# A change to a kernel

A Trainium2 kernel in Tile for eight cores. Each change is traced through the code before it is run; then its result is given, and at the end why.

## The inputs

From the reference program:

~~~python
kernel_name = 'mk_seq_postln_d2_jaxref_r8_1ee4e5'
~~~

The reference program's inputs, by name, type and shape, before any split over the cores:

~~~text
L0_attn_x: bfloat16 [4, 1024, 128]
L0_attn_W0: bfloat16 [256, 128]
L0_attn_b0: bfloat16 [256]
L0_attn_W1: bfloat16 [256, 128]
L0_attn_b1: bfloat16 [256]
L0_ffn_wg: bfloat16 [8, 128]
L0_ffn_w1: bfloat16 [8, 256, 128]
L0_ffn_w3: bfloat16 [8, 256, 128]
L0_ffn_w2: bfloat16 [8, 128, 256]
L1_attn_Wq: bfloat16 [128, 512]
L1_attn_Wk: bfloat16 [128, 64]
L1_attn_Wv: bfloat16 [128, 64]
L1_attn_Wo: bfloat16 [256, 128]
L1_ffn_gate_w: bfloat16 [8, 128]
L1_ffn_gate_b: bfloat16 [8]
L1_ffn_w1: bfloat16 [8, 128, 256]
L1_ffn_b1: bfloat16 [8, 256]
L1_ffn_w2: bfloat16 [8, 256, 128]
L1_ffn_b2: bfloat16 [8, 128]
~~~

## The kernel

This version passes the check below. Parts that the changes do not touch are left out, as marked.

~~~python
import numpy as np
import concourse.bass as bass
from concourse import mybir
LIMIT = 70.0 * 70.0 * 32.0
BF = mybir.dt.bfloat16
F32 = mybir.dt.float32
AF = mybir.ActivationFunctionType
ALU = mybir.AluOpType
AX = mybir.AxisListType
def input_shard_spec():
    return {"L0_attn_x": (("core_a", "core_b"), None, None)}
def _tables():
    import ml_dtypes
    bf = ml_dtypes.bfloat16
    ident = np.eye(128, dtype=np.float32)
    inv = 1.0 / 10000.0 ** (np.arange(0, 8, 2, dtype=np.float32) / 8.0)
    pos = np.arange(1024, dtype=np.float32)
    fr = pos[:, None] * inv[None, :]
    cos = np.cos(np.concatenate([fr, fr], -1)).astype(np.float32) - 1.0
    sin = np.sin(np.concatenate([fr, fr], -1)).astype(np.float32)
    sgn = np.array([-1.0] * 4 + [1.0] * 4, np.float32)
    c8 = cos.T
    s8 = (sin * sgn[None, :]).T
    perm = (np.arange(2)[:, None, None] * 256 + np.arange(128)[None, None, :] * 2 + np.arange(2)[None, :, None]).reshape(-1)
    tab = np.zeros((128, 2, 512), np.float32)
    for half in range(2):
        p = half * 512 + perm
        tab[:64, half] = np.tile(c8[:, p], (8, 1))
        tab[64:, half] = np.tile(s8[:, p], (8, 1))
    ktab = np.zeros((32, 2, 512), np.float32)
    for half in range(2):
        p = half * 512 + perm
        ktab[:16, half] = np.tile(c8[:, p], (2, 1))
        ktab[16:, half] = np.tile(s8[:, p], (2, 1))
    selq = np.zeros((128, 2, 128), np.float32)
    for h in range(8):
        for i in range(8):
            selq[h * 8 + i, h // 4, (h % 4) * 32 + i] = 1
            selq[64 + h * 8 + i, h // 4, (h % 4) * 32 + i] = 1
    selk = np.zeros((128, 2, 128), np.float32)
    for g in range(2):
        for i in range(8):
            for r in range(4):
                selk[g * 8 + i, g, r * 32 + i] = 1
                selk[16 + g * 8 + i, g, r * 32 + i] = 1
    const = np.concatenate(
        [ident, selq.reshape(128, 256), selk.reshape(128, 256)], 1
    ).astype(bf)
    wsel = np.zeros((128, 8, 128), np.float32)
# ... lines 50 to 54 left out
    const = np.concatenate([const, wsel.reshape(128, 1024).astype(bf), hsel.astype(bf)], 1)
    return const, tab, ktab
def kernel(tc, ins, outs):
    nc = tc.nc
# ... lines 59 to 63 left out
    with (
        tc.sbuf_pool(name="w", bufs=1) as W,
        tc.sbuf_pool(name="work", bufs=2) as K,
        tc.tile_pool(name="dr", bufs=1, space=bass.MemoryType.DRAM) as DR,
        tc.manual_schedule(),
    ):
        ones = W.tile([128, 512], BF, name="ones")
        nc.vector.memset(ones[:, 0:256], 1.0)
        nc.vector.memset(ones[:, 256:512], 1.0)
        xT = W.tile([128, 4, 256], BF, name="xT")
        const = W.tile([128, 1716], BF, name="const")
        identb = W.tile([128, 128], BF, name="identb")
        W01 = [W.tile([128, 2, 128], BF, name=f"W01_{l}") for l in range(2)]
        brow = [W.tile([2, 128], BF, name=f"brow{l}") for l in range(2)]
        xd = ins["L0_attn_x"]
        x_in = W.tile([128, 2, 128], BF, name="x_in")
        xT0 = W.tile([128, 256], BF, name="xT0")
# ... lines 81 to 95 left out
        selq = const[:, 128:384].rearrange("p (g c) -> p g c", g=2)
        selk = const[:, 384:640].rearrange("p (g c) -> p g c", g=2)
        wsel = const[0:8, 640:1664].rearrange("p (e c) -> p e c", e=8)
        mhalf = W.tile([128, 4], F32, name="mhalf")
        nc.vector.memset(mhalf[:], -0.5)
        w1T = W.tile([128, 8, 256], BF, name="w1T")
        w3T = W.tile([128, 8, 256], BF, name="w3T")
        w2T = W.tile([128, 2, 8, 128], BF, name="w2T")
        wgn = W.tile([16, 128], BF, name="wgn")
# ... lines 105 to 110 left out
        Wq = W.tile([128, 512], BF, name="Wq")
        Wk = W.tile([128, 64], BF, name="Wk")
        Wv = W.tile([128, 64], BF, name="Wv")
        Wo = W.tile([128, 2, 128], BF, name="Wo")
        nc.sync.dma_start(out=Wq[:], in_=ins["L1_attn_Wq"][:, :])
        nc.sync.dma_start(out=Wk[:], in_=ins["L1_attn_Wk"][:, :])
        nc.sync.dma_start(out=Wv[:], in_=ins["L1_attn_Wv"][:, :])
        nc.sync.dma_start(out=Wo[:], in_=ins["L1_attn_Wo"].rearrange("(g p) o -> p g o", p=128))
        tab = W.tile([128, 512], F32, name="tab")
        ktab = W.tile([32, 2, 512], F32, name="ktab")
        m1 = W.tile([128, 8, 256], BF, name="m1")
        m2 = W.tile([128, 8, 2, 128], BF, name="m2")
        b1n = W.tile([8, 256], BF, name="b1n")
        b2n = W.tile([8, 128], BF, name="b2n")
        gbn = W.tile([1, 8], BF, name="gbn")
# ... lines 126 to 130 left out
        epsc = W.tile([128, 1], F32, name="epsc")
        nc.vector.memset(epsc[:], 1e-5)
        def ln_act(mr):
            mv, rs = mr
            ve = K.tile([128, 2], F32, tag="lnve", bufs=4)
            nc.scalar.activation(ve[:], mv[:, :, 1], AF.Ln, bias=epsc[:])
            nc.scalar.activation(rs[:], ve[:], AF.Exp, scale=-0.5)
        def ln_stats(s_ps, on_act=False, later=False):
            mv = K.tile([128, 2, 2], F32, tag="lnmv", bufs=4)
            st = K.tile([128, 2, 6], F32, tag="lnst", bufs=4)
# ... lines 141 to 144 left out
            rs = K.tile([128, 2], F32, tag="lnrs", bufs=4)
            if on_act:
                ln_act((mv, rs))
            elif not later:
                ve = K.tile([128, 2], F32, tag="lnve", bufs=4)
                nc.vector.tensor_scalar(ve[:], mv[:, :, 1], 1e-5, None, op0=ALU.add)
                nc.gpsimd.tensor_tensor(rs[:], ve[:], mhalf[:, 0:2], op=ALU.pow)
            return mv, rs
        def ln_norm_v(s_ps, xs2, mr):
            mv, rs = mr
            for k in range(2):
                nc.vector.tensor_scalar(xs2[k], s_ps[:, k, :], mv[:, k, 0:1], rs[:, k : k + 1], op0=ALU.subtract, op1=ALU.mult)
        def ln_norm_a(s_ps, xs2, mr):
            mv, rs = mr
            nb = K.tile([128, 2], F32, tag="lnnb", bufs=4)
            nc.vector.scalar_tensor_tensor(nb[:], mv[:, :, 0], -1.0, rs[:], op0=ALU.mult, op1=ALU.mult)
            for k in range(2):
                nc.scalar.activation(xs2[k], s_ps[:, k, :], AF.Identity, bias=nb[:, k : k + 1], scale=rs[:, k : k + 1])
        def warm(P, n, cols=512):
            wt = P.tile([128, cols], F32, tag="b", name="wt")
            for _ in range(n):
                nc.tensor.matmul(wt[:], lhsT=ones[:, 0:128], rhs=ones[:, 0:cols], start=True, stop=True)
        x1 = [W.tile([128, 128], F32, name=f"x1_{j}") for j in range(4)]
        x1T = W.tile([128, 512], BF, name="x1T")
        x2p = [W.tile([128, 2, 128], F32, name=f"x2_{a}") for a in range(2)]
        x2 = [x2p[j // 2][:, j % 2, :] for j in range(4)]
        x2T = W.tile([128, 512], BF, name="x2T")
        x3p = [W.tile([128, 2, 128], F32, name=f"x3_{a}") for a in range(2)]
        x3 = [x3p[j // 2][:, j % 2, :] for j in range(4)]
        x3T = W.tile([128, 512], BF, name="x3T")
        x2all = W.tile([128, 8, 512], BF, name="x2all")
        yall = [W.tile([128, 8, 256], BF, name="yall0")]
        yall1 = W.tile([128, 8, 2, 128], BF, name="yall1")
        qT = [W.tile([128, 512], BF, name=f"qT{g}") for g in range(2)]
        kT = [[W.tile([128, 512], BF, name=f"kT{g}{hh}") for hh in range(2)] for g in range(2)]
        V = [W.tile([128, 4, 64], BF, name=f"V{hh}") for hh in range(2)]
        gT = [W.tile([128, 512], F32, name=f"gT{g}") for g in range(2)]
        oT = [[W.tile([128, 256], BF, name=f"oT{g}{a}") for a in range(2)] for g in range(2)]
        with tc.psum_pool(name="ps1", bufs=6, reuse_waits="tile") as P, tc.sbuf_pool(name="k1", bufs=2) as K1:
            W01T = [W.tile([128, 2, 128], BF, name=f"W01T{l}") for l in range(2)]
            bia = [W.tile([128, 2], F32, name=f"bia{l}") for l in range(2)]
            bneg = [W.tile([128, 2], F32, name=f"bneg{l}") for l in range(2)]
            bhalf = [W.tile([128, 2], F32, name=f"bhalf{l}") for l in range(2)]
            def wpose(l):
                tp = P.tile([128, 256], BF, tag="b")
                for g in range(2):
                    nc.tensor.transpose(tp[:, g * 128 : (g + 1) * 128], W01[l][:, g, :], ident)
                (nc.vector.tensor_copy if l else nc.scalar.copy)(W01T[l][:].rearrange("p g e -> p (g e)"), tp[:])
            def bpose(l):
                tpb = P.tile([128, 2], BF, tag="b")
                nc.tensor.transpose(tpb[:], brow[l][:], ident[0:2, 0:2])
                nc.vector.tensor_copy(bia[l][:], tpb[:])
                nc.vector.tensor_scalar(bneg[l][:], bia[l][:], -1.0, None, op0=ALU.mult)
                nc.vector.tensor_scalar(bhalf[l][:], bia[l][:], 0.5, None, op0=ALU.add)
            warm(P, 7, 256)
            wpose(0)
            tp = P.tile([128, 256], BF, tag="b")
# ... lines 202 to 205 left out
            CH = 256
            h1T = [W.tile([128, CH], BF, name=f"h1T{c}") for c in range(4)]
            h2q = [W.tile([128, 2, CH], F32, name=f"h2q{a}") for a in range(2)]
            sT = [W.tile([128, CH], F32, name=f"sT{a}") for a in range(2)]
            identf = W.tile([128, 128], F32, name="identf")
            ga, gps, gth, gbb = {}, {}, {}, {}
            nc.gpsimd.tensor_copy(identf[:], ident)
            def h2c(c):
                return h2q[c % 2][:, c // 2, :]
            def g_mm(c, l):
                rhs = (xT0[:] if c == 0 else xT[:, c, :]) if l == 0 else h1T[c][:]
                ps, th = {}, {}
                for g in (1, 0):
                    ps[g] = P.tile([128, CH], F32, tag="b", name=f"ps{g}")
                    nc.tensor.matmul(ps[g][:], lhsT=W01T[l][:, g, :], rhs=rhs, start=True, stop=True)
                for g in (1, 0):
                    th[g] = K1.tile([128, CH], F32, tag=f"sg{g}", bufs=4, name=f"th{g}")
                    nc.scalar.activation(th[g][:], ps[g][:], AF.Sigmoid, bias=bia[l][:, g : g + 1])
                a = K1.tile([128, CH], F32, tag="aa", bufs=3)
                if l == 0 or c >= 2:
                    nc.scalar.activation(a[:], ps[0][:], AF.Sigmoid, bias=bneg[l][:, 0:1], scale=-1.0)
                ga[c, l], gps[c, l], gth[c, l] = a, ps, th
            def g_gate(c, l, last=False):
                ps, th = gps[c, l], gth[c, l]
                gg = K1.tile([128, CH], F32, tag="gg", bufs=2)
                nc.vector.scalar_tensor_tensor(gg[:], ps[1][:], bhalf[l][:, 1:2], th[1][:], op0=ALU.add, op1=ALU.max)
                bb = K1.tile([128, CH], F32, tag="bb", bufs=3)
                if l == 1 and c < 2:
                    nc.gpsimd.tensor_scalar(ga[c, l][:], th[0][:], -1.0, 1.0, op0=ALU.mult, op1=ALU.add)
                (nc.vector if last else nc.gpsimd).tensor_tensor(bb[:], gg[:], th[0][:], op=ALU.mult)
                gbb[c, l] = bb
            def g_scan(c, l):
                if l == 0:
                    dst = h1T[c][:]
                    init = 0.5 if c == 0 else h1T[c - 1][:, CH - 1 : CH]
                else:
                    dst = h2c(c)
                    init = 0.5 if c == 0 else h2c(c - 1)[:, CH - 1 : CH]
                nc.vector.tensor_tensor_scan(dst, ga[c, l][:], gbb[c, l][:], init, op0=ALU.mult, op1=ALU.add)
            xh = xT[:].rearrange("p (h a) t -> p a h t", a=2)
            def own_sum(a, eng):
                half = half_g if eng is nc.gpsimd else half_v
                eng.tensor_tensor(
                    sT[a][:],
                    h2q[a][:, bass.ds(half, 1), :].rearrange("p o t -> p (o t)"),
                    xh[:, a, bass.ds(half, 1), :].rearrange("p o t -> p (o t)"),
                    op=ALU.add,
                )
            wgT = W.tile([128, 16], F32, name="wgT")
            wg9 = W.tile([128, 10], F32, name="wg9")
            wgb = W.tile([128, 16], BF, name="wgb")
            wsum = W.tile([128, 16], F32, name="wsum")
            b1T = W.tile([128, 2, 8], F32, name="b1T")
# ... lines 259 to 279 left out
            tpw = P.tile([128, 16], BF, tag="b")
# ... lines 281 to 291 left out
            s_ab = [P.tile([128, n, 128], F32, tag="acc", bufs=2, name=f"s_ab{n}") for n in (3, 1)]
            def sabj(j):
                return s_ab[j // 3][:, j % 3, :]
            def stats4(row, a, on_act):
                mv = K.tile([128, 2, 2], F32, tag="lnmv", bufs=4)
                st = K.tile([128, 2, 6], F32, tag="lnst", bufs=4)
# ... lines 298 to 301 left out
                rs = K.tile([128, 2], F32, tag="lnrs", bufs=4)
                if on_act:
                    ln_act((mv, rs))
                else:
                    ve = K.tile([128, 2], F32, tag="lnve", bufs=4)
                    nc.vector.tensor_scalar(ve[:], mv[:, :, 1], 1e-5, None, op0=ALU.add)
                    nc.gpsimd.tensor_tensor(rs[:], ve[:], mhalf[:, 0:2], op=ALU.pow)
                return mv, rs
            def norm4(row, dst, mrs_, at=1):
                nb = K.tile([128, 1], F32, tag="lnnb", bufs=4)
                for j in range(4):
                    mv, rs = mrs_[j // 2]
                    m_, r_ = mv[:, j % 2, 0:1], rs[:, j % 2 : j % 2 + 1]
                    if j == at:
                        mv3, rs3 = mrs_[1]
                        nc.vector.scalar_tensor_tensor(nb[:], mv3[:, 1, 0:1], -1.0, rs3[:, 1:2], op0=ALU.mult, op1=ALU.mult)
                    if j < 3:
                        nc.vector.tensor_scalar(dst[j], row(j), m_, r_, op0=ALU.subtract, op1=ALU.mult)
                    else:
                        nc.scalar.activation(dst[j], row(j), AF.Identity, bias=nb[:], scale=r_)
            lg = P.tile([128, 4, 10], F32, tag="b")
            def rows(a):
                sv = sT[a][:].rearrange("p (t j) -> p j t", j=2)
                for j in range(2):
                    nc.tensor.transpose(sabj(2 * a + j), sv[:, j, :], identf[:])
                for j in range(2):
                    nc.tensor.matmul(lg[:, 2 * a + j, :], lhsT=sv[:, j, :], rhs=wg9[:], start=True, stop=True)
            rows(0)
            tsum = P.tile([128, 16], F32, tag="b")
# ... lines 331 to 342 left out
            l8 = K.tile(B8, F32, tag="l8")
            mW = K.tile(B8, F32, tag="mW")
            nc.vector.tensor_tensor(mW[:], lg[:, :, 8:9].to_broadcast(B8), wsum[:, 0:8].unsqueeze(1).to_broadcast(B8), op=ALU.mult)
            nc.vector.tensor_tensor(l8[:], lg[:, :, 0:8], mW[:], op=ALU.subtract)
            s8 = K.tile(B8, F32, tag="s8")
            for j in range(4):
                nc.vector.max(s8[:, j, :], l8[:, j, :])
            norm4(sabj, [t[:] for t in x1], mrs)
            sm = K.tile([128, 4], F32, tag="sm")
            nc.vector.tensor_tensor(sm[:], s8[:, :, 0], s8[:, :, 1], op=ALU.add)
            dd = K.tile(B8, F32, tag="dd")
            nc.vector.scalar_tensor_tensor(dd[:], sm[:].unsqueeze(2).to_broadcast(B8), -0.5, l8[:], op0=ALU.mult, op1=ALU.add)
            kp = K.tile(B8, F32, tag="kp")
            nc.vector.tensor_tensor(kp[:], l8[:], s8[:, :, 1:2].to_broadcast(B8), op=ALU.is_ge)
            dr = K.tile(B8, F32, tag="dr")
            for a in range(2):
                nc.vector.tensor_tensor(dr[:, 2 * a : 2 * a + 2], dd[:, 2 * a : 2 * a + 2], mrs[a][1][:].unsqueeze(2).to_broadcast([128, 2, 8]), op=ALU.mult)
            for hj in range(2):
                tp = P.tile([128, 256], F32, tag="b")
                for j in range(2):
                    nc.tensor.transpose(tp[:, j * 128 : (j + 1) * 128], x1[2 * hj + j][:], identf[:])
                if hj:
                    warm(P, 2, 256)
                cs = slice(256 * hj, 256 * hj + 256)
                nc.scalar.copy(x1T[:, cs], tp[:])
            sgd = K.tile(B8, F32, tag="sgd")
            nc.scalar.activation(sgd[:], dr[:], AF.Tanh)
            acc = [P.tile([128, n, 128], F32, tag="acc", bufs=2, name=f"acc{n}") for n in (3, 1)]
            def accj(j):
                return acc[j // 3][:, j % 3, :]
            x1h = W.tile([128, 512], BF, name="x1h")
            x1l = W.tile([128, 512], BF, name="x1l")
# ... lines 375 to 378 left out
            def resid1(xs_, start):
                for a, sl in ((0, slice(0, 384)), (1, slice(384, 512))):
                    nc.tensor.matmul(acc[a][:].rearrange("p j h -> p (j h)"), lhsT=ident, rhs=xs_[:, sl], start=start, stop=False, skip_group_check=True)
            xw = [W.tile([128, 512], BF, name=f"xw{e}") for e in range(8)]
            sls, acts = {}, {}
            def m_p1(e, i):
                p1 = P.tile([128, 512], F32, tag="b")
                nc.tensor.matmul(p1[:], lhsT=w1T[:, e, i * 128 : (i + 1) * 128], rhs=x1T[:], start=True, stop=True)
                sl = K1.tile([128, 512], BF, tag="sl", bufs=8)
                nc.scalar.activation(sl[:], p1[:], AF.Silu)
                sls[e, i] = sl
            def m_p3(e, i):
                if i == 0:
                    acts[e] = K1.tile([128, 2, 512], BF, tag="act", bufs=4, name=f"act{e}")
                p3 = P.tile([128, 512], F32, tag="b")
                nc.tensor.matmul(p3[:], lhsT=w3T[:, e, i * 128 : (i + 1) * 128], rhs=xw[e][:], start=True, stop=True)
                nc.vector.tensor_tensor(acts[e][:, i, :], p3[:], sls[e, i][:], op=ALU.mult)
            def m_y(e):
                for j in range(4):
                    for i in range(2):
                        nc.tensor.matmul(
                            accj(j),
                            lhsT=acts[e][:, i, j * 128 : (j + 1) * 128],
                            rhs=w2T[:, i, e, :],
                            start=False,
                            stop=(e == 7 and i == 1),
                            skip_group_check=True,
                        )
            def scale_x(e):
                bc = P.tile([128, 512], F32, tag="b")
                nc.tensor.matmul(bc[:], lhsT=wsel[:, e, :], rhs=w1e[:], start=True, stop=True)
                if e != 1:
                    nc.vector.tensor_tensor(xw[e][:], bc[:], x1T[:], op=ALU.mult)
                else:
                    bcs = K.tile([128, 512], BF, tag="bcs", bufs=1)
                    nc.scalar.copy(bcs[:], bc[:])
                    nc.gpsimd.tensor_tensor(xw[e][:], bcs[:], x1T[:], op=ALU.mult)
            wbs = {}
            wdr = DR.tile([8, 512], BF, name="wdr")
            def load_w():
                nc.sync.dma_start(out=wdr[:, :], in_=w1e[:])
                for lo, hi, q in ((3, 5, nc.sync), (5, 8, nc.sync)):
                    wb = W.tile([128, hi - lo, 512], BF, name=f"wb{lo}")
                    q.dma_start(out=wb[:], in_=wdr[lo:hi, :].partition_broadcast(128))
                    for e in range(lo, hi):
                        wbs[e] = wb[:, e - lo, :]
            def scale_p(e):
                (nc.vector if e == 3 else nc.gpsimd).tensor_tensor(xw[e][:], wbs[e], x1T[:], op=ALU.mult)
            m_p1(0, 0)
            m_p1(0, 1)
            sgh = K.tile([128, 4, 8], F32, tag="sgh")
            nc.vector.tensor_scalar(sgh[:], sgd[:], 0.5, 0.5, op0=ALU.mult, op1=ALU.add)
            web = K.tile([128, 4, 8], BF, tag="web")
            nc.vector.tensor_tensor(web[:], sgh[:], kp[:], op=ALU.mult)
            wtp = P.tile([8, 512], BF, tag="b")
# ... lines 434 to 437 left out
            w1e = K.tile([8, 512], BF, tag="weT")
# ... lines 439 to 465 left out
            nc.gpsimd.dma_start(out=tab[:], in_=tab_d[:, bass.ds(half_g, 1), :].rearrange("p h t -> p (h t)"))
            nc.gpsimd.dma_start(out=ktab[:, 0], in_=ktab_d[:, bass.ds(half_g, 1), :].rearrange("p h t -> p (h t)"))
            nc.gpsimd.dma_start(out=ktab[:, 1], in_=ktab_d[:, bass.ds(other_g, 1), :].rearrange("p h t -> p (h t)"))
            wuv = W.tile([128, 2, 8, 8], BF, name="wuv")
            wq8 = Wq[:, 0:256].rearrange("p (h d) -> p h d", d=32)
            nc.gpsimd.tensor_copy(wuv[:, 0], wq8[:, :, 0:8])
            nc.gpsimd.tensor_copy(wuv[:, 1, :, 0:4], wq8[:, :, 4:8])
            nc.gpsimd.tensor_copy(wuv[:, 1, :, 4:8], wq8[:, :, 0:4])
            kuvw = W.tile([128, 2, 2, 8], BF, name="kuvw")
# ... lines 475 to 478 left out
            wkr = W.tile([128, 2, 4, 32], BF, name="wkr")
# ... lines 480 to 484 left out
            for hj in range(2):
                tp = P.tile([128, 256], F32, tag="b")
                for j in range(2):
                    nc.tensor.transpose(tp[:, j * 128 : (j + 1) * 128], x2[2 * hj + j], identf[:])
                (nc.scalar.copy if hj else nc.vector.tensor_copy)(x2T[:, 256 * hj : 256 * hj + 256], tp[:])
            with tc.collective(replica_groups=[list(range(8))], shared_outs=[x2all[:]], sems=1) as cc:
                (recv,) = cc.sems
                inc = cc.remote_dma_broadcast_einops(x2all[:], x2T[:], remote_sem=recv, repeat="R p f -> S p R f")
                cc.wait_inc(recv, inc, acquire=[x2all[:]])
            x2h = [W.tile([128, 2, 128], BF, name=f"x2h{a}") for a in range(2)]
            x2l = [W.tile([128, 2, 128], BF, name=f"x2l{a}") for a in range(2)]
            for a in range(2):
                nc.gpsimd.tensor_copy(x2h[a][:], x2p[a][:])
                nc.gpsimd.tensor_tensor(x2l[a][:], x2p[a][:], x2h[a][:], op=ALU.subtract)
            kuc = K.tile([32, 512], BF, tag="kuc")
            uvc = K.tile([128, 512], BF, tag="uvc")
            a_, b_ = slice(0, 256), slice(256, 512)
            kw, uw = kuvw[:].rearrange("p a h i -> p (a h i)"), wuv[:].rearrange("p a h i -> p (a h i)")
            def half_mm(w, rows_, cs):
                t = P.tile([rows_, 256], F32, tag="b", name="hm")
                nc.tensor.matmul(t[:], lhsT=w, rhs=x2T[:, cs], start=True, stop=True)
                return t
            kua = half_mm(kw, 32, a_)
            uva = half_mm(uw, 128, a_)
            nc.vector.tensor_tensor(kuc[:, a_], kua[:], ktab[:, 0, a_], op=ALU.mult)
            nc.vector.tensor_tensor(uvc[:, a_], uva[:], tab[:, a_], op=ALU.mult)
            uvb = half_mm(uw, 128, b_)
            kub = half_mm(kw, 32, b_)
            nc.vector.tensor_tensor(uvc[:, b_], uvb[:], tab[:, b_], op=ALU.mult)
            nc.vector.tensor_tensor(kuc[:, b_], kub[:], ktab[:, 0, b_], op=ALU.mult)
            wk0 = wkr[:, 0].rearrange("p r d -> p (r d)")
            prj = {}
            for what, cs in (("k", a_), ("q", a_), ("q", b_), ("k", b_)):
                w, sel, r = (wk0, selk[0:32, 0, :], kuc) if what == "k" else (Wq[:, 0:128], selq[:, 0, :], uvc)
                t = P.tile([128, 256], F32, name="prj", **({"tag": "b"} if cs is a_ else {"tag": "acc", "bufs": 2}))
                prj[what, cs.start] = (t, sel, r, cs)
            def prj_x(what, cs):
                t = prj[what, cs.start][0]
                nc.tensor.matmul(t[:], lhsT=wk0 if what == "k" else Wq[:, 0:128], rhs=x2T[:, cs], start=True, stop=False)
            def prj_s(what, cs):
                t, sel, r, cs = prj[what, cs.start]
                nc.tensor.matmul(t[:], lhsT=sel, rhs=r[:, cs], start=False, stop=True)
            prj_x("k", a_)
            prj_s("k", a_)
            nc.scalar.copy(kT[0][0][:, a_], prj["k", 0][0][:])
            prj_x("q", a_)
            prj_x("q", b_)
            prj_s("q", a_)
            nc.scalar.copy(qT[0][:, a_], prj["q", 0][0][:])
            prj_s("q", b_)
            nc.scalar.copy(qT[0][:, b_], prj["q", 256][0][:])
            prj_x("k", b_)
            prj_s("k", b_)
            nc.vector.tensor_copy(kT[0][0][:, b_], prj["k", 256][0][:])
        isq = 1.0 / float(np.sqrt(32.0))
        oslot = nc.s_assert_within(pid_v + 1 - half_v - half_v, 0, 7)
        with tc.psum_pool(name="ps2", bufs=3, reuse_waits="tile") as P, tc.sbuf_pool(name="k2", bufs=2, reuse_waits="tile") as K2:
            acc_o = {}
            acc_l = {}
            steps = [(g, kt) for g in range(2) for kt in range(8)]
            prs = {}
            sts = {}
            def qk(n):
                g, kt = steps[n]
                hh, j = divmod(kt, 4)
                sts[n] = [P.tile([128, 2, 512], F32, tag="s", name=f"s{n}_{hp}") for hp in range(2)]
                for hp in range(2):
                    for u in range(2):
                        r = 32 * (hp * 2 + u)
                        nc.tensor.matmul(
                            sts[n][hp][:, u, :],
                            lhsT=kT[g][hh][r : r + 32, j * 128 : (j + 1) * 128],
                            rhs=qT[g][r : r + 32, :],
                            start=True,
                            stop=True,
                        )
            def ex(n, hp):
                pr = K2.tile([128, 2, 512], BF, tag="pr", bufs=12)
                nc.scalar.activation(pr[:], sts[n][hp][:], AF.Exp, scale=isq)
                prs[n, hp] = pr
            def pv(lst, order=(0, 1)):
                for what in order:
                    for n, hp in lst:
                        g, kt = steps[n]
                        hh, j = divmod(kt, 4)
                        if g not in acc_o:
                            acc_o[g] = P.tile([128, 512], F32, tag="o", bufs=1, name=f"acc_o{g}")
                            acc_l[g] = P.tile([128, 512], F32, tag="l", bufs=1, name=f"acc_l{g}")
                        for u in range(2):
                            r = 32 * (hp * 2 + u)
                            dst = (acc_o if what == 0 else acc_l)[g]
                            lh = V[hh][:, j, g * 32 : (g + 1) * 32] if what == 0 else ones[:, 0:32]
                            nc.tensor.matmul(dst[r : r + 32, :], lhsT=lh, rhs=prs[n, hp][:, u, :], start=(kt == 0), stop=(kt == 7))
            scr = [0]
            def scratch(shape):
                scr[0] ^= 1
                return P.tile(shape, F32, tag="ol"[scr[0]], bufs=1, name="scr")
            x2o = W.tile([128, 512], BF, name="x2o")
            xs = x2o[:]
            kuo = {}
            def v_own():
                t = scratch([128, 4, 64])
                for j in range(4):
                    nc.tensor.matmul(t[:, j, :], lhsT=x2T[:, j * 128 : (j + 1) * 128], rhs=Wv[:], start=True, stop=True)
                nc.vector.tensor_copy(V[0][:], t[:])
            def v_oth():
                t = scratch([128, 4, 64])
                for j in range(4):
                    nc.tensor.matmul(
                        t[:, j, :],
                        lhsT=x2o[:, j * 128 : (j + 1) * 128],
                        rhs=Wv[:],
                        start=True,
                        stop=True,
                    )
                nc.vector.tensor_copy(V[1][:], t[:])
            def ku_oth():
                nc.vector.tensor_copy(x2o[:], x2all[:, bass.ds(oslot, 1), :].rearrange("p a t -> p (a t)"))
                t = scratch([32, 512])
                nc.tensor.matmul(t[:], lhsT=kuvw[:].rearrange("p a h i -> p (a h i)"), rhs=xs, start=True, stop=True)
                kuo[0] = K.tile([32, 512], BF, tag="kuc", name="kuo")
                nc.vector.tensor_tensor(kuo[0][:], t[:], ktab[:, 1, :], op=ALU.mult)
            def k_proj(g, hh):
                t = scratch([128, 512])
                nc.tensor.matmul(t[:], lhsT=wkr[:, g].rearrange("p r d -> p (r d)"), rhs=xs if hh else x2T[:], start=True, stop=False)
                nc.tensor.matmul(t[:], lhsT=selk[0:32, g, :], rhs=(kuo[0] if hh else kuc)[:], start=False, stop=True)
                nc.vector.tensor_copy(kT[g][hh][:], t[:])
            gcs, ges = {}, {}
            def gate_a(g):
                t = scratch([128, 512])
                nc.tensor.matmul(t[:], lhsT=Wq[:, 256 + g * 128 : 384 + g * 128], rhs=x2T[:], start=True, stop=True)
                gcs[g] = K2.tile([128, 512], F32, tag="gc", name="gc")
                nc.vector.tensor_scalar(gcs[g][:], t[:], -80.0, None, op0=ALU.max)
            def gate_b(g):
                ges[g] = K2.tile([128, 512], F32, tag="ge", name="ge")
                nc.scalar.activation(ges[g][:], gcs[g][:], AF.Exp, scale=-1.0)
            def gate_c(g):
                nc.vector.tensor_scalar(ges[g][:], ges[g][:], 1.0, None, op0=ALU.add)
                gr = K2.tile([128, 512], F32, tag="gr", name="gr", bufs=1)
                nc.vector.reciprocal(gr[:], ges[g][:])
                nc.gpsimd.tensor_tensor(gT[g][:], gcs[g][:], gr[:], op=ALU.mult)
            def q_proj1():
                t = scratch([128, 512])
                nc.tensor.matmul(t[:], lhsT=Wq[:, 128:256], rhs=x2T[:], start=True, stop=False)
                nc.tensor.matmul(t[:], lhsT=selq[:, 1, :], rhs=uvc[:], start=False, stop=True)
                nc.vector.tensor_copy(qT[1][:], t[:])
            fin = {}
            def finish0():
                lc = K2.tile([128, 512], F32, tag="lnl", bufs=1)
                nc.vector.tensor_copy(lc[:], acc_l[0][:])
                og = K2.tile([128, 512], F32, tag="og", bufs=1)
                nc.vector.tensor_tensor(og[:], acc_o[0][:], gT[0][:], op=ALU.mult)
                fin[0] = (lc, og)
            def finish0b():
                lc, og = fin[0]
                rl = K2.tile([128, 512], F32, tag="rl", bufs=1)
                nc.vector.reciprocal(rl[:], lc[:])
                for a in range(2):
                    nc.gpsimd.tensor_tensor(oT[0][a][:], og[:, 256 * a : 256 * a + 256], rl[:, 256 * a : 256 * a + 256], op=ALU.mult)
            def finish1():
                pieces = []
                for a in range(2):
                    cs = slice(256 * a, 256 * a + 256)
                    lnl = K2.tile([128, 256], F32, tag="lnl1", name="lnl1")
                    rl = K2.tile([128, 256], F32, tag="rl1", name="rl1")
                    og = K2.tile([128, 256], F32, tag="og1", name="og1")
                    nc.scalar.activation(lnl[:], acc_l[1][:, cs], AF.Ln)
                    nc.scalar.activation(rl[:], lnl[:], AF.Exp, scale=-1.0)
                    nc.vector.tensor_tensor(og[:], acc_o[1][:, cs], gT[1][:, cs], op=ALU.mult)
                    pieces.append((og, rl))
                for a in range(2):
                    og, rl = pieces[a]
                    nc.vector.tensor_tensor(oT[1][a][:], og[:], rl[:], op=ALU.mult)
            flag = W.tile([1, 1], mybir.dt.int32, name="flag")
            norms = [lambda: qT[0], lambda: qT[1]] + [lambda g=g, hh=hh: kT[g][hh] for g in range(2) for hh in range(2)]
            sq = xw[2:8]
            chk = {}
            def square(j):
                t = norms[j]()
                nc.vector.tensor_tensor(sq[j][:], t[:], t[:], op=ALU.mult)
            def check_a():
                cn = P.tile([32, 512], F32, tag="o", bufs=1, name="cn")
                for j in range(6):
                    nc.tensor.matmul(cn[:], lhsT=const[:, 1664 + 20 - 4 * j : 1664 + 52 - 4 * j], rhs=sq[j][:], start=(j == 0), stop=(j == 5))
                chk[0] = W.tile([32, 1], F32, name="chkm")
                nc.vector.reduce_max(chk[0][:], cn[:], axis=AX.X)
            def check_b():
                ct = P.tile([1, 32], F32, tag="l", bufs=1, name="ct")
                nc.tensor.transpose(ct[:], chk[0][:], identf[0:32, 0:32])
                mq = W.tile([1, 2], F32, name="chkq")
                nc.vector.reduce_max(mq[:, 0:1], ct[:, 0:8], axis=AX.X)
                nc.vector.reduce_max(mq[:, 1:2], ct[:, 8:24], axis=AX.X)
                pq = W.tile([1, 1], F32, name="chkp")
                nc.vector.tensor_tensor(pq[:], mq[:, 0:1], mq[:, 1:2], op=ALU.mult)
                nc.vector.tensor_scalar(flag[:], pq[:], LIMIT, None, op0=ALU.is_le)
            ET = mybir.EngineType
            safe = {}
            def load_flag():
                safe[0] = nc.values_load(flag[0:1, 0:1], min_val=0, max_val=1, skip_runtime_bounds_check_because="the flag is the 0 or 1 of a comparison")
            def exact():
# ... lines 685 to 690 left out
                for g in range(2):
                    nc.vector.tensor_copy(qc[:, 512 * g : 512 * g + 512], qT[g][:])
                    for hh in range(2):
                        nc.vector.tensor_copy(kc[:, 2 * g + hh, :], kT[g][hh][:])
                kcc = kc.rearrange("p h t -> p (h t)")
                for g in range(2):
                    with tc.For_i(512 * g, 512 * g + 512, 128) as c:
                        mx = K.tile([128, 4], F32, tag="mx", name="mx")
                        cur = xw[2][:, 0:128]
                        nc.vector.tensor_copy(cur, qc[:, bass.ds(c, 128)])
                        for u in range(4):
                            st = P.tile([128, 2, 512], F32, tag="s", name="sx")
                            for hh in range(2):
                                nc.tensor.matmul(st[:, hh, :], lhsT=cur[32 * u : 32 * u + 32, :], rhs=kc[32 * u : 32 * u + 32, 2 * g + hh, :], start=True, stop=True)
                            nc.vector.reduce_max(mx[:, u : u + 1], st[:].rearrange("p h k -> p (h k)"), axis=AX.X)
                        nc.vector.tensor_scalar(nm.rearrange("p (u r) -> p u r", u=4)[:, :, 0], mx[:], -1.0, None, op0=ALU.mult)
                        tp = P.tile([128, 2, 512], F32, tag="s", name="tpx")
                        nc.tensor.matmul(tp[:, 0, 0:128], lhsT=nm, rhs=ident, start=True, stop=True)
                        nc.vector.tensor_copy(mrow[:, bass.ds(c, 128)], tp[:, 0, 0:128])
                for g in range(2):
# ... lines 711 to 716 left out
                    with tc.For_i(0, 8, 1) as kt:
# ... lines 718 to 720 left out
                        for hp in range(2):
                            st = P.tile([128, 2, 512], F32, tag="s", name="sx")
                            for u in range(2):
                                r = 32 * (hp * 2 + u)
                                nc.tensor.matmul(st[:, u, :], lhsT=kcur[r : r + 32, :], rhs=qc[r : r + 32, 512 * g : 512 * g + 512], start=True, stop=False)
                                nc.tensor.matmul(st[:, u, :], lhsT=ones[r : r + 32, 0:128], rhs=mrow[r : r + 32, 512 * g : 512 * g + 512], start=False, stop=True)
                            pr = K2.tile([128, 2, 512], BF, tag="pr", bufs=12)
                            nc.scalar.activation(pr[:], st[:], AF.Exp, scale=isq)
                            for u in range(2):
                                r = 32 * (hp * 2 + u)
                                nc.tensor.matmul(ao[r : r + 32, :], lhsT=vcur[:, g * 32 : (g + 1) * 32], rhs=pr[:, u, :], start=False, stop=False, skip_group_check=True)
                                nc.tensor.matmul(al[r : r + 32, :], lhsT=ones[:, 0:32], rhs=pr[:, u, :], start=False, stop=False, skip_group_check=True)
                    for t in (ao, al):
                        for r in range(0, 128 if g == 0 else 64, 32):
                            nc.tensor.matmul(t[r : r + 32, :], lhsT=xw[0][:, 128:160], rhs=ones[:], start=False, stop=True)
                    if g == 1:
                        nc.vector.memset(prs[15, 1][:], 0.0)
                        break
                    og = K2.tile([128, 512], F32, tag="og", bufs=1)
                    nc.vector.tensor_tensor(og[:], ao[:], gT[g][:], op=ALU.mult)
                    rl = K2.tile([128, 512], F32, tag="rl", bufs=1)
                    nc.vector.reciprocal(rl[:], al[:])
                    for a in range(2):
                        nc.vector.tensor_tensor(oT[g][a][:], og[:, 256 * a : 256 * a + 256], rl[:, 256 * a : 256 * a + 256], op=ALU.mult)
            def warm2(n):
                t = scratch([128, 512])
                for _ in range(n):
                    nc.tensor.matmul(t[:], lhsT=ones[:, 0:128], rhs=ones[:], start=True, stop=True)
            extra = {0: [v_own, lambda: warm2(3), ku_oth], 1: [v_oth, lambda: k_proj(0, 1)], 2: [q_proj1, lambda: k_proj(1, 0)], 3: [lambda: k_proj(1, 1), lambda: gate_a(0)], 4: [lambda: gate_a(1), lambda: gate_b(0)], 5: [lambda: gate_b(1), lambda: [square(j) for j in range(6)]], 6: [lambda: gate_c(0)], 9: [check_a], 10: [check_b], 11: [finish0b], 12: [lambda: gate_c(1)], 13: [load_flag]}
            fold = {
                0: [],
                1: [],
                2: [],
                3: [],
                4: [[(0, 0), (0, 1)], [(1, 0), (1, 1)]],
                5: [[(2, 0), (2, 1)], [(3, 0), (3, 1)]],
                6: [[(4, 0), (4, 1)], [(5, 0), (5, 1)]],
                7: [[(6, 0), (6, 1)], [(7, 0)]],
                8: [[(7, 1)]],
                9: [],
                10: [],
                11: [[(8, 0), (8, 1)], [(9, 0), (9, 1)]],
                12: [[(10, 0), (10, 1)], [(11, 0), (11, 1)]],
                13: [[(12, 0), (12, 1)], [(13, 0)]],
            }
            qk(0)
            warm2(4)
            for n in range(16):
                ex(n, 0)
                if n + 1 < 16:
                    qk(n + 1)
                ex(n, 1)
                for f in extra.get(n, ()):
                    f()
                for lst in fold.get(n, [[(n - 1, 1), (n, 0)]]):
                    pv(lst)
                if n == 8:
                    finish0()
            with tc.If(safe[0] == 0):
                exact()
            pv([(15, 1)], (1, 0))
            finish1()
        with tc.psum_pool(name="ps3", bufs=6, reuse_waits="tile") as P:
            s_ab = [P.tile([128, 2, 128], F32, tag="acc", bufs=2, name=f"s3_{a}") for a in range(2)]
            sTp = [P.tile([128, 2, 128], F32, tag="b", name=f"s3T_{a}") for a in range(2)]
            wg2b = W.tile([128, 10], BF, name="wg2b")
            nc.gpsimd.memset(wg2b[:, 8:10], 1.0 / 128.0)
            nc.gpsimd.tensor_copy(wg2b[:, 0:8], wgT[:, 8:16])
            def x2_in(a):
                for xx in (x2h, x2l):
                    nc.tensor.matmul(s_ab[a][:].rearrange("p j h -> p (j h)"), lhsT=ident, rhs=xx[a][:].rearrange("p j h -> p (j h)"), start=(xx is x2h), stop=False, skip_group_check=True)
            def x2T_in(a):
                for xx in (x2h, x2l):
                    for j in range(2):
                        nc.tensor.matmul(sTp[a][:, j, :], lhsT=xx[a][:, j, :], rhs=ident, start=(xx is x2h and j == 0), stop=False, skip_group_check=True)
# ... lines 796 to 798 left out
            gbp = P.tile([128, 8], F32, tag="b")
            nc.tensor.matmul(gbp[:], lhsT=ones[0:1, 0:128], rhs=gbn[:], start=True, stop=True)
            tpw = P.tile([128, 16], BF, tag="b")
# ... lines 802 to 804 left out
            s3h = [W.tile([128, 256], BF, name=f"s3h{a}") for a in range(2)]
            s3l = [W.tile([128, 256], BF, name=f"s3l{a}") for a in range(2)]
            mv = K.tile([128, 4, 2], F32, tag="lnmv4")
            st = K.tile([128, 4, 6], F32, tag="lnst4")
            lg = P.tile([128, 4, 10], F32, tag="b")
# ... lines 810 to 827 left out
            ve = K.tile([128, 4], F32, tag="lnve4")
            rs = K.tile([128, 4], F32, tag="lnrs4")
            nb = K.tile([128, 4], F32, tag="lnnb4")
            nc.scalar.activation(ve[:], mv[:, :, 1], AF.Ln, bias=epsc[:])
            nc.scalar.activation(rs[:], ve[:], AF.Exp, scale=-0.5)
            nc.vector.scalar_tensor_tensor(nb[:], mv[:, :, 0], -1.0, rs[:], op0=ALU.mult, op1=ALU.mult)
            warm(P, 2)
            for k in range(4):
                if k < 2:
                    nc.vector.tensor_scalar(x3[k], s_ab[0][:, k, :], mv[:, k, 0:1], rs[:, k : k + 1], op0=ALU.subtract, op1=ALU.mult)
                else:
                    nc.scalar.activation(x3[k], s_ab[1][:, k - 2, :], AF.Identity, bias=nb[:, k : k + 1], scale=rs[:, k : k + 1])
            for hj in range(2):
                tp = P.tile([128, 256], F32, tag="b")
# ... lines 842 to 844 left out
            x3h = [W.tile([128, 256], BF, name=f"x3h{a}") for a in range(2)]
            x3l = [W.tile([128, 256], BF, name=f"x3l{a}") for a in range(2)]
# ... lines 847 to 850 left out
            we = W.tile([128, 4, 8], F32, name="we2")
            web2 = W.tile([128, 4, 8], BF, name="web2")
            def router():
                B8 = [128, 4, 8]
                l8 = K.tile(B8, F32, tag="l8b")
                mW2 = K.tile(B8, F32, tag="mW")
                nc.vector.tensor_tensor(mW2[:], lg[:, :, 8:9].to_broadcast(B8), wsum[:, 8:16].unsqueeze(1).to_broadcast(B8), op=ALU.mult)
                nc.vector.tensor_tensor(mW2[:], lg[:, :, 0:8], mW2[:], op=ALU.subtract)
                nc.vector.tensor_tensor(mW2[:], mW2[:], rs[:].unsqueeze(2).to_broadcast(B8), op=ALU.mult)
                nc.vector.tensor_tensor(l8[:], mW2[:], gbp[:].unsqueeze(1).to_broadcast(B8), op=ALU.add)
                s8 = K.tile(B8, F32, tag="s8b")
                for k in range(4):
                    nc.vector.max(s8[:, k, :], l8[:, k, :])
                dd = K.tile(B8, F32, tag="ddb")
                nc.vector.tensor_tensor(dd[:], l8[:], s8[:, :, 0:1].to_broadcast(B8), op=ALU.subtract)
                ex_ = K.tile(B8, F32, tag="sgdb")
                nc.scalar.activation(ex_[:], dd[:], AF.Exp)
                kp = K.tile(B8, F32, tag="kpb")
                nc.vector.tensor_tensor(kp[:], l8[:], s8[:, :, 1:2].to_broadcast(B8), op=ALU.is_ge)
                se = K.tile([128, 4], F32, tag="smb")
                nc.vector.reduce_sum(se[:], ex_[:], axis=AX.X)
                re = K.tile([128, 4], F32, tag="reb")
# ... lines 873 to 877 left out
            def resid(hj):
                accs[hj] = P.tile([128, 2, 128], F32, tag="acc", bufs=2, name=f"acc2{hj}")
                for start, xx in ((True, x3h), (False, x3l)):
                    nc.tensor.matmul(accs[hj][:].rearrange("p j h -> p (j h)"), lhsT=ident, rhs=xx[hj][:], start=start, stop=False, skip_group_check=True)
            def bias2_t():
                wtp = P.tile([8, 512], BF, tag="b")
                for k in range(4):
                    nc.tensor.transpose(wtp[:, k * 128 : (k + 1) * 128], web2[:, k, :], ident)
                weT2 = K.tile([8, 512], BF, tag="weTb", name="weT2")
                nc.scalar.copy(weT2[:], wtp[:])
                return weT2
            def bias2(hj):
                for k in range(2 * hj, 2 * hj + 2):
                    nc.tensor.matmul(accs[hj][:, k % 2, :], lhsT=weT2[:, k * 128 : (k + 1) * 128], rhs=b2n[:], start=False, stop=False, skip_group_check=True)
            def e_p1(n):
                hj, e = divmod(n, 8)
                act = K.tile([128, 2, 256], BF, tag="act2", bufs=6, name="act2")
                p1 = P.tile([128, 2, 256], F32, tag="b")
                for i in range(2):
                    nc.tensor.matmul(p1[:, i, :], lhsT=m1[:, e, :].rearrange("p (h two) -> p two h", two=2)[:, i, :], rhs=x3T[:, 256 * hj : 256 * hj + 256], start=True, stop=True)
                for i in range(2):
                    if n in (4, 7, 10):
                        nc.vector.tensor_scalar(act[:, i, :], p1[:, i, :], b1T[:, i, e : e + 1], 0.0, op0=ALU.add, op1=ALU.max)
                    else:
                        nc.scalar.activation(act[:, i, :], p1[:, i, :], AF.Relu, bias=b1T[:, i, e : e + 1])
                acts[n] = act
            def e_y(n):
                hj, e = divmod(n, 8)
                y = P.tile([128, 2, 128], F32, tag="b")
# ... lines 907 to 909 left out
                z = K.tile([128, 2, 128], F32 if e < 6 else BF, tag="zf" if e < 6 else "z", bufs=4)
                nc.vector.tensor_tensor(z[:], y[:], we[:, 2 * hj : 2 * hj + 2, e : e + 1].to_broadcast([128, 2, 128]), op=ALU.mult)
                zs[n] = z
                if e in (1, 3, 5):
                    zp = K.tile([128, 2, 128], BF, tag="zp", bufs=3)
                    nc.gpsimd.tensor_tensor(zp[:], zs[n - 1][:], z[:], op=ALU.add)
                    zs[n] = zp
            def e_acc(n):
                hj, e = divmod(n, 8)
                if e in (0, 2, 4):
                    return
                nc.tensor.matmul(accs[hj][:].rearrange("p j h -> p (j h)"), lhsT=ident, rhs=zs[n][:].rearrange("p j h -> p (j h)"), start=False, stop=(e == 7), skip_group_check=True)
# ... lines 922 to 925 left out
            with tc.collective(replica_groups=[list(range(8))], shared_outs=[yall[0][:], yall1[:]], sems=3) as cc:
                xh = [W.tile([128, 2, 128], BF, name="x40")]
                xh1 = [W.tile([128, 128], BF, name=f"x41{k}") for k in range(2)]
                def send1(k):
                    cc.remote_dma_broadcast_einops(yall1[:, :, k, :], xh1[k][:], remote_sem=cc.sems[1 + k], repeat="R p f -> S p R f")
                def send(hj):
                    cc.remote_dma_broadcast_einops(yall[hj][:], xh[hj][:].rearrange("p j d -> p (j d)"), remote_sem=cc.sems[hj], repeat="R p f -> S p R f")
# ... lines 933 to 961 left out
                nb = K.tile([128, 2], F32, tag="lnnb", bufs=4)
# ... lines 963 to 973 left out
~~~

## The check

Each version is built for the chip and then run in the instruction-level simulator with its race detector on. The run must end, and the outputs must be finite and agree with the reference within bounds. A version can fail by a data race, a semaphore race, a deadlock, NaN or inf, wrong values, a read of memory that it has not written, or a refusal by the build. The simulator fills memory that was never written with NaN and refuses most reads of bytes that still belong to an earlier tile. Tile gives a tile its slot at its first write; tiles of one tag take their slots in the order in which the code first writes them, while other ready work may be reordered; a deadlock over slots is found when the kernel is built.

## Change 1, to the kernel above

~~~diff
--- before.py
+++ after.py
@@ -509,9 +509,13 @@
             nc.vector.tensor_tensor(kuc[:, a_], kua[:], ktab[:, 0, a_], op=ALU.mult)
             nc.vector.tensor_tensor(uvc[:, a_], uva[:], tab[:, a_], op=ALU.mult)
             uvb = half_mm(uw, 128, b_)
-            kub = half_mm(kw, 32, b_)
             nc.vector.tensor_tensor(uvc[:, b_], uvb[:], tab[:, b_], op=ALU.mult)
-            nc.vector.tensor_tensor(kuc[:, b_], kub[:], ktab[:, 0, b_], op=ALU.mult)
+            gcs, ges = {}, {}
+            gcs[0] = W.tile([128, 512], F32, name="gc0")
+            ges[0] = W.tile([128, 512], F32, name="ge0")
+            gp0 = P.tile([128, 512], F32, tag="acc", bufs=2, name="gp0")
+            nc.tensor.matmul(gp0[:], lhsT=Wq[:, 256:384], rhs=x2T[:], start=True, stop=True)
+            nc.scalar.activation(ges[0][:], gp0[:], AF.Exp, scale=-1.0)
             wk0 = wkr[:, 0].rearrange("p r d -> p (r d)")
             prj = {}
             for what, cs in (("k", a_), ("q", a_), ("q", b_), ("k", b_)):
@@ -533,9 +537,10 @@
             nc.scalar.copy(qT[0][:, a_], prj["q", 0][0][:])
             prj_s("q", b_)
             nc.scalar.copy(qT[0][:, b_], prj["q", 256][0][:])
+            nc.vector.tensor_copy(gcs[0][:], gp0[:])
+            kub = half_mm(kw, 32, b_)
+            nc.vector.tensor_tensor(kuc[:, b_], kub[:], ktab[:, 0, b_], op=ALU.mult)
             prj_x("k", b_)
-            prj_s("k", b_)
-            nc.vector.tensor_copy(kT[0][0][:, b_], prj["k", 256][0][:])
         isq = 1.0 / float(np.sqrt(32.0))
         oslot = nc.s_assert_within(pid_v + 1 - half_v - half_v, 0, 7)
         with tc.psum_pool(name="ps2", bufs=3, reuse_waits="tile") as P, tc.sbuf_pool(name="k2", bufs=2, reuse_waits="tile") as K2:
@@ -609,17 +614,17 @@
                 nc.tensor.matmul(t[:], lhsT=wkr[:, g].rearrange("p r d -> p (r d)"), rhs=xs if hh else x2T[:], start=True, stop=False)
                 nc.tensor.matmul(t[:], lhsT=selk[0:32, g, :], rhs=(kuo[0] if hh else kuc)[:], start=False, stop=True)
                 nc.vector.tensor_copy(kT[g][hh][:], t[:])
-            gcs, ges = {}, {}
+            gts = {}
             def gate_a(g):
-                t = scratch([128, 512])
+                t = gts[g] = scratch([128, 512])
                 nc.tensor.matmul(t[:], lhsT=Wq[:, 256 + g * 128 : 384 + g * 128], rhs=x2T[:], start=True, stop=True)
                 gcs[g] = K2.tile([128, 512], F32, tag="gc", name="gc")
-                nc.vector.tensor_scalar(gcs[g][:], t[:], -80.0, None, op0=ALU.max)
+                nc.vector.tensor_copy(gcs[g][:], t[:])
             def gate_b(g):
                 ges[g] = K2.tile([128, 512], F32, tag="ge", name="ge")
                 nc.scalar.activation(ges[g][:], gcs[g][:], AF.Exp, scale=-1.0)
             def gate_c(g):
-                nc.vector.tensor_scalar(ges[g][:], ges[g][:], 1.0, None, op0=ALU.add)
+                nc.vector.tensor_scalar(ges[g][:], ges[g][:], 1e35, 1.0, op0=ALU.min, op1=ALU.add)
                 gr = K2.tile([128, 512], F32, tag="gr", name="gr", bufs=1)
                 nc.vector.reciprocal(gr[:], ges[g][:])
                 nc.gpsimd.tensor_tensor(gT[g][:], gcs[g][:], gr[:], op=ALU.mult)
@@ -746,7 +751,7 @@
                 t = scratch([128, 512])
                 for _ in range(n):
                     nc.tensor.matmul(t[:], lhsT=ones[:, 0:128], rhs=ones[:], start=True, stop=True)
-            extra = {0: [v_own, lambda: warm2(3), ku_oth], 1: [v_oth, lambda: k_proj(0, 1)], 2: [q_proj1, lambda: k_proj(1, 0)], 3: [lambda: k_proj(1, 1), lambda: gate_a(0)], 4: [lambda: gate_a(1), lambda: gate_b(0)], 5: [lambda: gate_b(1), lambda: [square(j) for j in range(6)]], 6: [lambda: gate_c(0)], 9: [check_a], 10: [check_b], 11: [finish0b], 12: [lambda: gate_c(1)], 13: [load_flag]}
+            extra = {0: [v_own, lambda: warm2(3), ku_oth], 1: [v_oth, lambda: k_proj(0, 1)], 2: [q_proj1, lambda: k_proj(1, 0)], 3: [lambda: k_proj(1, 1)], 4: [lambda: gate_a(1)], 5: [lambda: gate_b(1), lambda: [square(j) for j in range(6)]], 6: [lambda: gate_c(0)], 9: [check_a], 10: [check_b], 11: [finish0b], 12: [lambda: gate_c(1)], 13: [load_flag]}
             fold = {
                 0: [],
                 1: [],
@@ -764,7 +769,9 @@
                 13: [[(12, 0), (12, 1)], [(13, 0)]],
             }
             qk(0)
-            warm2(4)
+            prj_s("k", b_)
+            nc.vector.tensor_copy(kT[0][0][:, b_], prj["k", 256][0][:])
+            warm2(3)
             for n in range(16):
                 ex(n, 0)
                 if n + 1 < 16:
~~~

### Trace

1. The diff, hunk by hunk.
 - Hunk 1: `kub` and its multiply into `kuc[:, b_]` leave their place. `gcs[0]` and `ges[0]` become `W` tiles `gc0`/`ge0` (2 KiB per partition each). `gp0`, a PSUM tile of tag `acc`, takes the gate matmul over `Wq[:, 256:384]`, and ScalarE writes `exp(-x)` into `ges[0]`.
 - Hunk 2: a VectorE copy `gp0` → `gcs[0]`, then `kub` and its multiply, then `prj_x("k", b_)`. The closing `prj_s("k", b_)` and the copy into `kT[0][0][:, b_]` leave the `ps1` block.
 - Hunk 3: the clamp at -80 becomes a plain copy. `gate_c` now does `min 1e35, add 1`. `gts` keeps a handle to the scratch tile.
 - Hunk 4: `gate_a(0)` leaves trip 3 and `gate_b(0)` leaves trip 4.
 - Hunk 5: after `qk(0)` come `prj_s("k", b_)` and its copy. `warm2(4)` becomes `warm2(3)`.

2. Sizes and operands in hunk 1. `gp0` is 512 fp32, 2048 bytes, exactly one bank, so the Trainium skill's one-bank rule for a matmul output is met. The largest earlier `acc` tile, `[128, 3, 128]`, is 1536 bytes, which is padded to a bank. `ps1` stays at 6 `b` + 2 `acc` = 8 banks. `lhsT` is [128,128] and `rhs` [128,512], both bf16. ScalarE may read PSUM and write SBUF. `Wq` came by DMA far above, and `x2T` was filled by the `for hj` loop in both halves. `W` grows by 4 KiB while `K2` keeps its tags, so no tight limit is visible.

3. The `acc` slots: can the new tile make a cycle? First writes in code order are `gp0`, then `("q", 256)` by `prj_x("q", b_)`, then `("k", 256)` by `prj_x("k", b_)`. With two slots, the third may take the slot of `gp0`. The readers of `gp0` are `nc.scalar.activation(ges[0][:], gp0[:], ...)` and `nc.vector.tensor_copy(gcs[0][:], gp0[:])`, and both are written before `prj_x("k", b_)`. The two engines read one bank, and simultaneous reads by two engines collide on the chip. Tile's bank tracker serializes two engines on the same bank of a tensor, so these reads are ordered. The earlier `accj` tiles are done once `x2` is formed. No cycle arises here.

4. The `b` slots: `kua`, `uva`, `uvb`, `prj k 0`, `prj q 0`, `kub` are written in that order, six tiles for six slots. `kub` is read by the multiply with `ktab[:, 0, b_]` right after its matmul, so it depends on nothing later than itself. `kuc[:, b_]` is thus written before `prj_s("k", b_)`, its first reader, and before `k_proj(1, 0)`, which reads all of `kuc`.

5. The accumulation group of `("k", 256)`: `prj_x` has `start=True, stop=False`, and `prj_s` follows only after `qk(0)`. Does a matmul between them clear its bits? A `first_mm` clears only its own bank and quadrants, as the Trainium skill states for PSUM. `qk(0)` starts groups in its own `s` tiles. The question therefore becomes whether an `s` tile shares the bank of `("k", 256)`.

6. That tile was made in `ps1`, and `ps1` has closed when `prj_s` runs. `ps2` holds `s` with 3 slots of 4096 bytes (6 banks), `o` with one bank and `l` with one bank: 8 in all. So some `ps2` slot covers the live bank.
 In `ps1` tag `b` is first written by `warm(P, 7, 256)`, ahead of `acc`. Laid out in that order, `b` has banks 0 to 5 and `acc` 6 and 7. In `ps2` tag `s` is first written by `qk(0)`, giving banks 0 to 5, with `o` and `l` on 6 and 7. `qk(0)` writes two `s` tiles, banks 0 to 3.
 On that layout the live bank falls under `o` or `l`, first written by `warm2(3)` or `v_own`, both after the copy out of the projection. With `reuse_waits="tile"` such a tile waits for the accessors of the old one, and those are already issued.

7. What if `s` lay over `acc`? Then `qk(0)` on TensorE would wait for a release that needs `prj_s`, which is queued behind it: a hang. The printed tags and their order of first write point to the other layout. Whether the builder refuses a tile used after its `with` block is not shown by any printed line, so this remains an open risk.

8. Who reads `kT[0][0][:, b_]` before its late copy? `qk(0)` has `kt=0`, columns 0:128. `qk(1)`, issued in trip 0, reads 128:256. `qk(2)` in trip 1 reads 256:384, after the copy. `square(2)` is in trip 5. Both halves of `qT[0]` were written inside `ps1`. All these reads see written bytes.

9. Scratch parity: the calls are warm2 `l`, v_own `o`, warm2 `l`, ku_oth `o`, v_oth `l`, k_proj(0,1) `o`, q_proj1 `l`, k_proj(1,0) `o`, k_proj(1,1) `l`, then `gate_a(1)` on `o`. The first `pv` comes in trip 4, after `gate_a(1)` has written and copied out its tile. `acc_o[0]` then waits for that copy, whose inputs do not depend on `pv`.

10. Gate arithmetic: `gate_c(0)` in trip 6 reads `ges[0]` and `gcs[0]`, both written in `ps1`; `gT[0]` is ready before `finish0` in trip 8. For `g=1`, trips 4, 5 and 12 keep write before read. Without the clamp `exp(-x)` overflows only for x below about -88. The gate input is a normalised row times weights, so such a size is not expected. `min 1e35` bounds the sum, and x/(1+exp(-x)) is unchanged for ordinary x. Immediates on VectorE are legal.

11. Left-out lines: the omitted part of `exact` does not decide any of this.

12. Forecast: no definite fault stands. The riskiest access is `prj_s("k", b_)` into a `ps1` tile after `ps1` closes. It is covered by the copy to `kT[0][0][:, b_]` standing before `warm2(3)`, with `qk(0)` on other banks. A refusal by the build or a slot cycle there is the main way this could go wrong.

Verdict before the run: it passes the check (chance of passing: 56 in 100).

### Result

The version deadlocked.

~~~text
concourse.bass_interp.DeadlockException: Deadlock detected!
Core 0, ins I-820, BassTilePoolBoundary (release boundary of pool ps1) from kernel.py::183 deadlocked waiting for instruction I-858, InstMatmult from kernel.py::530 to complete in instruction I-820
Core 0, ins I-820, BassTilePoolBoundary (release boundary of pool ps1) from kernel.py::183 deadlocked waiting for instruction I-859, InstTensorCopy from kernel.py::773 to complete in instruction I-820
Core 0, ins I-820, BassTilePoolBoundary (release boundary of pool ps1) from kernel.py::183 deadlocked waiting for instruction I-2136, BassTileRelease from test.py::544 to start in instruction I-820
Core 0, ins I-844, BassTilePoolBoundary (alloc boundary of pool ps2) from kernel.py::546 deadlocked waiting for instruction I-820, BassTilePoolBoundary (release boundary of pool ps1) from kernel.py::183 to start in instruction I-844
Core 0, ins I-854, InstMatmult from kernel.py::559 deadlocked waiting for instruction I-844, BassTilePoolBoundary (alloc boundary of pool ps2) from kernel.py::546 to complete in instruction I-854
Core 0, ins I-855, InstMatmult from kernel.py::559 deadlocked waiting for instruction I-844, BassTilePoolBoundary (alloc boundary of pool ps2) from kernel.py::546 to complete in instruction I-855
Core 0, ins I-855, InstMatmult from kernel.py::559 deadlocked waiting for instruction I-854, InstMatmult from kernel.py::559 to start in instruction I-855
Core 0, ins I-856, InstMatmult from kernel.py::559 deadlocked waiting 
~~~

## Trying a fix

The release boundary of `ps1` (I-820) waits for I-858, the `prj_s` matmul of line 530, I-859, the copy of line 773, and I-2136, a release, likely that of the `("k", 256)` tile. The alloc boundary of `ps2` (I-844) waits for I-820, and the first `qk(0)` matmuls (I-854, I-855, line 559) wait for I-844. The change put `prj_s("k", b_)` and its copy after `qk(0)`. Under `tc.manual_schedule()` TensorE's queue keeps the order of the code, so I-858 stands behind I-854 and the circle closes. The last line is cut. Step 6 let bank layout decide, but the pool boundary holds `qk(0)` on any layout; step 7 made the hang depend on layout too. A repair can put every access of a `ps1` tile ahead of the first `ps2` matmul. Directly after `prj_x("k", b_)`, inside `ps1`, both operands are ready. No other printed `ps1` tile is used later.

~~~diff
--- before.py
+++ after.py
@@ -542,4 +542,6 @@
             nc.vector.tensor_tensor(kuc[:, b_], kub[:], ktab[:, 0, b_], op=ALU.mult)
             prj_x("k", b_)
+            prj_s("k", b_)
+            nc.vector.tensor_copy(kT[0][0][:, b_], prj["k", 256][0][:])
         isq = 1.0 / float(np.sqrt(32.0))
         oslot = nc.s_assert_within(pid_v + 1 - half_v - half_v, 0, 7)
@@ -770,6 +772,4 @@
             }
             qk(0)
-            prj_s("k", b_)
-            nc.vector.tensor_copy(kT[0][0][:, b_], prj["k", 256][0][:])
             warm2(3)
             for n in range(16):
~~~

The last matmul and copy on `("k", 256)` now precede `qk(0)`, so the `ps1` boundary waits only for work ahead of it. `kub` and its multiply already fill `kuc[:, b_]` before `prj_s`. The three `acc` tiles use two slots, and both readers of `gp0` precede the third. No space is added and scratch parity stays. The gate moved out of trips 3 and 4, with its later clamp, is untested past the hang, a small remaining risk. Chance of passing: 90 in 100.

The patched version passed the check.

The pass confirms that no second fault lay behind the deadlock in the check; the patched version was not run on a chip. The patch cures the fault. It gives up one part of the change: `prj_s("k", b_)` and its copy again precede `qk(0)`, so the matmuls of `qk(0)` no longer stand ahead of the projection's wait for `kuc[:, b_]`. The moved gate stays, though no run tested it alone. A projection of these columns made wholly on a `ps2` tile after `qk(0)`, as `k_proj` makes its own, would also keep every `ps1` access ahead of the boundary.

## Why change 1 failed

The message settles the rule for the order in which the build places instructions: `ps1` and `ps2` change hands through one release boundary and one alloc boundary. An access of a `ps1` tile that stands in TensorE's order behind the first `ps2` matmul therefore closes a circle on any bank layout. The printed part of the message ends before the wait of I-858 itself; that link follows from the order of the code, which `tc.manual_schedule()` keeps on TensorE's queue. Before change 1, `prj_s("k", b_)` and its copy stood inside the `ps1` block, so that pool could close before `qk(0)`.

On a chip. The build stops while the instructions are being ordered, so no program exists and nothing reaches a chip.

The trace in hindsight. Step 6 went wrong. It saw that `prj_s` runs after `ps1` has closed, then reasoned bank by bank: "With `reuse_waits="tile"` such a tile waits for the accessors of the old one". Whatever such a tile waits for, the message shows `qk(0)` held by the boundaries of the two pools. The bank layout was inferred from the order of first write, with no printed line to support it.

Step 7 described the true cycle, "a hang", but made it depend on that layout and took the other layout as the likely one. Step 12 leaned on both, though it named a slot cycle there as a risk.

The printed code showed the shape beforehand: `qk(0)`, the first user of `ps2`, precedes on TensorE a matmul whose tile comes from the closed `ps1`. The scratch parity in step 9 and the read order in step 8 recount correctly.

To carry over. When a change moves the last use of a pool's tile past the end of its `with` block, check whether an instruction of the next pool on the same memory precedes that use on the same engine, or must otherwise come before it. Here the pools change hands through whole-pool boundaries, so disjoint banks do not break the cycle.
